# A change to a kernel

A Trainium2 kernel in raw Bass. Each change is traced through the code before it is run; then its result is given, and at the end why.

## The inputs

From the reference program:

~~~python
kernel_name = 'mk_seq_postln_d2_jaxref_r8_15b184'
~~~

The reference program's inputs, by name, type and shape:

~~~text
L0_attn_x: float32 [4, 1024, 128]
L0_attn_Wqkv: float32 [384, 128]
L0_attn_Wout: float32 [128, 128]
L0_ffn_Wg: float32 [8, 128]
L0_ffn_W1: float32 [8, 256, 128]
L0_ffn_W2: float32 [8, 256, 128]
L0_ffn_W3: float32 [8, 128, 256]
L1_attn_w_qkv: float32 [384, 128]
L1_attn_w_out: float32 [128, 128]
L1_attn_b_out: float32 [128]
L1_ffn_rW1: float32 [128, 256]
L1_ffn_rb1: float32 [256]
L1_ffn_rW2: float32 [256, 4]
L1_ffn_rb2: float32 [4]
L1_ffn_We1: float32 [4, 128, 512]
L1_ffn_be1: float32 [4, 512]
L1_ffn_We2: float32 [4, 512, 128]
L1_ffn_be2: float32 [4, 128]
~~~

## The kernel

This version passes the check below. Parts that the changes do not touch are left out, as marked.

~~~python
from contextlib import ExitStack
import numpy as np
import concourse.bass as bass
from concourse import mybir
ALU = mybir.AluOpType
ACT = mybir.ActivationFunctionType
AXX = mybir.AxisListType.X
F32 = mybir.dt.float32
F32R = mybir.dt.float32r
U32 = mybir.dt.uint32
P = 128
B, T, D, H = 4, 1024, 128, 16
DK = D // H
NTOK = B * T
CH = 512
TPC = CH // P
CPB = T // CH
KT = T // P
NT = NTOK // P
HG = 4
G = H // HG
NG = B * G
SLOT = 32
E0, F0 = 8, 256
E1, F1 = 4, 512
NH = E0 * F0 // P
assert NH == E1 * F1 // P
SCALE = float(DK) ** -0.5
# ... lines 29 to 34 stand in the diff
        for kt in range(KT if not causal else (qc + 1) * TPC):
            for hp in range(HG // 2):
                q0 = max(qc * CH, kt * P) if causal else qc * CH
# ... lines 38 to 40 left out
class Layer:
    def __init__(self, n, sem):
        self.n = n
# ... lines 44 to 81 stand in the diff
    def at(self, base):
        self.base, self.n = base, 0
    def link(self, ins, apart=None):
        self.n += 1
        ins.then_inc(self.sem, 1)
        self.eng.wait_ge(self.sem, self.base + self.n)
        if apart is not None:
            self.eng.sem_inc(apart, 1)
def build_program(nc, d, out):
    with ExitStack() as ctx:
        def sb(name, shape, dt=F32):
            return ctx.enter_context(nc.sbuf_tensor(name, shape, dt))
        def sem(name):
            return ctx.enter_context(nc.semaphore(name))
        bank = [ctx.enter_context(nc.psum_tensor(f"bank{i}", [P, CH], F32)) for i in range(4)]
# ... lines 97 to 111 stand in the diff
        w2 = sb("w2", [P, E0, F0])
# ... lines 113 to 119 left out
        we2 = sb("we2", [P, NH, P])
# ... lines 121 to 148 stand in the diff
        mhalf = sb("mhalf", [P, TPC])
# ... lines 150 to 153 left out
        lead = sb("lead", [P, TPC])
# ... lines 155 to 168 stand in the diff
        class Stage:
            def __init__(self, n):
# ... lines 171 to 176 left out
                self.stored = sem(f"st{n}_stored")
                self.done = sem(f"st{n}_done")
                if n == 0:
# ... lines 180 to 185 stand in the diff
                self.gates = sem(f"st{n}_gates")
                self.gates_turned = sem(f"st{n}_gates_turned")
                self.gate_t = sem(f"st{n}_gate_t")
# ... lines 189 to 210 left out
                else:
# ... lines 212 to 228 stand in the diff
            r = slice(SLOT * j, SLOT * j + 3 * DK)
            nc.tensor.matmul(bank[1 + m % 2][:, :], q_st[p][r, qt * P:(qt + 1) * P],
                             k_st[p][r, half * CH:(half + 1) * CH],
                             start=True, stop=True).then_inc(L.smax_ready, 1)
        def pe_turn(pe, L, i, half, job):
            if half == 0:
                pe.wait_ge(L.negmax_ready, i + 1)
            pe.wait_ge(L.spare_free, job + 1)
            for t in range(TPC):
                last = nc.tensor.transpose(bank[3][0:2 * HG, t * P:(t + 1) * P],
                                           negmax2[:, half * TPC + t, :], ident[:, :])
            last.then_inc(L.spare_ready, 1)
# ... lines 241 to 254 stand in the diff
            pe.wait_ge(L.exp_done, i * L.S + s + 1)
            for a in range(2):
                j = 2 * hp + a
                r = slice(SLOT * j, SLOT * j + L.k_rows)
# ... lines 259 to 306 stand in the diff
                for m in range(L.max_jobs):
# ... lines 308 to 337 stand in the diff
                        act.wait_ge(L.aug_loaded[p], 32 * (i // 2 + 1))
                    act_turn(act, L, h, base + h)
        def act_attention(act, L):
# ... lines 341 to 375 stand in the diff
            nc.vector.tensor_reduce(negmax_h[:, qt, j, half:half + 1], bank[1 + m % 2][:, :], AXX, ALU.max,
                                    negate=True).then_inc(L.smax_free, 1)
        def dve_negmax(dve, L, i):
            dve.wait_ge(L.smax_free, NS + (i + 1) * L.max_jobs)
            c = dve_chain[0]
            c.link(nc.vector.tensor_tensor(negmax[:, :, :], negmax_h[:, :, :, 0], negmax_h[:, :, :, 1], ALU.min))
# ... lines 382 to 431 stand in the diff
                    c.at(total + (2 * u + k) * per)
                    dve_round(dve, L, 2 * u + 1 + k, True, True)
                    assert c.n == per
# ... lines 435 to 443 stand in the diff
                for j in range(HG):
                    src = scr[L.n][bass.ds(b, 1), 0:terms, bass.ds(g * HG * DK + j * DK, DK), :]
# ... lines 446 to 454 left out
        def sp_attention(sp, L):
# ... lines 456 to 460 left out
                sp_load_aug(sp, L, 1, 1)
# ... lines 462 to 484 stand in the diff
            return last
# ... lines 486 to 493 left out
        def sp_store_halves(sp, st, n, c, b, hh):
            sp.wait_ge(st.halves_lo, 2 * (c + 1))
            sp.wait_ge(st.halves_hi, 2 * (c + 1))
            for a, scr, order in ((0, q_scr, "hhll" if n == 0 else "hhl"), (1, k_scr, "hlhl" if n == 0 else "hlh")):
# ... lines 498 to 504 stand in the diff
                ins = nc.vector.bn_stats(st6[:, t, :], x[:, t, :])
# ... lines 506 to 546 left out
        YPC = [HPC, HPC + 1]
# ... lines 548 to 555 stand in the diff
                for t in range(TPC):
                    last = nc.tensor.matmul(bank[1][:, t * 8:t * 8 + 8], xt[0][:, t * P:(t + 1) * P], wg[:, :],
# ... lines 558 to 584 left out
            if layer == 0:
                pe.wait_ge(st.norm2, c + 1)
                pe_turn_tiles(bank[3], xs[1]).then_inc(st.xt2_turned, 1)
# ... lines 588 to 593 stand in the diff
                act.wait_ge(st.h_ready, c * (HPC + 1) + 1)
                for f in range(2):
                    last = nc.scalar.activation(rh[:, f, :], hbank[f], ACT.Gelu, bias=rb1[:, f:f + 1])
# ... lines 597 to 618 left out
            nc.scalar.activation(y_sb[:, :], bank[0][:, :], ACT.Copy).then_inc(st.y_saved, 1)
            if layer == 0:
                act.wait_ge(st.xt2_turned, c + 1)
# ... lines 622 to 629 stand in the diff
                ch.link(nc.vector.tensor_copy(sc8[:, :, :], bank[1][:, 0:TPC * 8].rearrange("p (t e) -> p t e", e=8)), apart)
# ... lines 631 to 663 left out
        def dve_rope_halves(dve, st, c, hh):
            dve.wait_ge(st.qkv_ready, c + 1)
            for a in range(2):
                nc.vector.tensor_tensor(rot[2 * a][:, :], hbank[2 * a], rope_a[:, hh * CH:(hh + 1) * CH], ALU.mult)
                nc.vector.tensor_tensor(rot[2 * a + 1][:, :], hbank[2 * a + 1], rope_b[:, hh * CH:(hh + 1) * CH],
                                        ALU.mult).then_inc(st.rot_done, 1)
        def dve_end_stage(dve, st, c, layer, hh, tile):
            ch = dve_chain[0]
# ... lines 672 to 681 stand in the diff
            dve.wait_ge(st.gbc_saved, NS + (c + 1) * n_e)
# ... lines 683 to 700 left out
            if layer == 0:
# ... lines 702 to 705 left out
                nc.vector.tensor_copy(v_all[:, bass.ds(tile, TPC), :],
# ... lines 707 to 713 stand in the diff
            pool_rstd(pool, pc, st.stats2, st.rstd2, c + 1)
# ... lines 715 to 720 left out
        def _(sp):
            for t, name in CONSTS:
                sp.dma_start(t[tuple(slice(None) for _ in t.shape)], d[name]).then_inc(const_loaded, 16)
            sp.dma_start(x_tm[:, :, :], x_tiles).then_inc(const_loaded, 16)
            for t, name in WEIGHTS:
# ... lines 726 to 732 stand in the diff
                                 gate_bc[:, 0, :]).then_inc(ones_stored, 16)
            sp.wait_ge(ones_stored, 16 * 2 * B)
            st = stages[0]
            with sp.Fori(0, B) as b:
                for hh in range(2):
                    c = 2 * b + hh
                    sp.wait_ge(st.x_turned, c + 1)
                    sp.dma_start(xs[0][:, :, :], x_tiles[:, bass.ds(c * TPC, TPC), :]).then_inc(st.x_in, 16)
# ... lines 741 to 746 stand in the diff
                    c = 2 * b + hh
# ... lines 748 to 754 left out
            with sp.Fori(0, 2 * B) as c:
                sp.wait_ge(st.norm2, c + 1)
                sp.dma_start(out_tiles[:, bass.ds(c * TPC, TPC), :], xs[1][:, :, :]).then_inc(st.stored, 16)
                sp.wait_ge(st.stored, 16 * (c + 1))
                sp.sem_inc(st.done, 1)
# ... lines 760 to 767 stand in the diff
            pc = Chain(pool, stages[1].pool_chain)
            with pool.Fori(0, 2 * B) as c:
# ... lines 770 to 776 stand in the diff
                pc.at(2 * c)
                pool_end_stage(pool, pc, stages[2], c, 1)
        @block.scalar
        def _(act):
            act.wait_ge(const_loaded, ALL_CONSTS)
            st = stages[0]
            with act.Fori(0, 2 * B) as c:
                act.wait_ge(st.x_turned, c + 2)
                nc.scalar.activation(xt[0][:, :], bank[3][:, :], ACT.Copy).then_inc(st.xt_ready, 1)
# ... lines 786 to 792 stand in the diff
                act_end_stage(act, stages[1], c, 0, 0)
# ... lines 794 to 797 left out
# ... lines 798 to 807 stand in the diff
                dve.sem_inc(st.done, 1)
            dve.sem_inc(stages[1].u_done, NS)
# ... lines 810 to 822 stand in the diff
                dve.wait_ge(st.stored, STORES[0] * (c + 1))
                dve.wait_ge(st.v_saved, c + 1)
# ... lines 825 to 831 stand in the diff
                    c = 2 * b + hh
                    ch.at(c * LINKS[0])
# ... lines 834 to 840 stand in the diff
                ch.at(1 + c * LINKS[1])
                dve_end_stage(dve, stages[2], c, 1, 0, c * TPC)
                assert ch.n == LINKS[1], ch.n
# ... lines 844 to 850 stand in the diff
                pe_turn_tiles(bank[3], xs[0]).then_inc(st.x_turned, 1)
# ... lines 852 to 859 left out
            pe.wait_ge(stages[1].done, 2 * B + 1)
# ... lines 861 to 877 stand in the diff
        er[e, e] = 1
    o["expert_row"] = er
    o["iota8"] = np.tile(np.arange(E0, dtype=f), (P, 1))
# ... lines 881 to 887 left out
    ang = np.outer(np.arange(T, dtype=f), inv).astype(f)
# ... lines 889 to 898 stand in the diff
# ... lines 899 to 919 left out
~~~

## The check

Each version is built for the chip and then run in the instruction-level simulator with its race detector on. The run must end, and the outputs must be finite and agree with the reference within bounds. A version can fail by a data race, a semaphore race, a deadlock, NaN or inf, wrong values, a read of memory that it has not written, or a refusal by the build. The simulator fills memory that was never written with NaN and refuses most reads of bytes that still belong to an earlier tile.

## Change 1, to the kernel above

~~~diff
--- before.py
+++ after.py
@@ -29,6 +29,10 @@
 CLIP = 10.0
 EPS = 1e-5
 NS = 2
+NP = 4
+AHEAD = 3
+VW = P + SLOT
+LO = 16
 def steps_of(causal):
     out = []
     for qc in range(CPB):
@@ -44,38 +48,55 @@
         self.causal = n == 0
         self.steps = steps_of(self.causal)
         self.S = len(self.steps)
+        assert self.S % NP == 0 and self.S % NS == 0
         self.last = [s for s, x in enumerate(self.steps) if x[5]]
         self.k_rows = 4 * DK if self.causal else 3 * DK + 2
-        first1 = self.last[0] + 1
-        self.norm_prev, self.proj_prev = 2, 5
-        self.norm_0, self.proj_0 = first1 + 2, first1 + 5
-        self.turn = [] if self.causal else [27, 28]
-        self.jobs0 = 2 + len(self.turn)
-        self.jobs = 4 + len(self.turn)
+        self.hi_on = ["dve" if self.causal and s % 4 == 1 else "act" for s in range(self.S)]
+        self.lo_on = ["pool" if (s % 4 == 3 if self.causal else s % 2 == 1) else "dve" for s in range(self.S)]
+        self.norm_prev, self.norm_0 = 2, self.last[0] + 3
+        self.max_from = 2
+        self.turn = [] if self.causal else [24, 25]
+        self.jobs0 = 1 + len(self.turn)
+        self.jobs = 2 + len(self.turn)
         self.max_jobs = 0 if self.causal else KT * HG * 2
+        self.v_used = [max(s for s, x in enumerate(self.steps) if x[1] == kt) for kt in range(KT)]
         self.stacks_loaded = [sem(f"l{n}_stacks_loaded{p}") for p in range(2)]
-        self.aug_loaded = [sem(f"l{n}_aug_loaded{p}") for p in range(2)]
         self.v_staged = sem(f"l{n}_v_staged")
         self.scores_ready = sem(f"l{n}_scores_ready")
         self.exp_done = sem(f"l{n}_exp_done")
-        self.clip_done = sem(f"l{n}_clip_done")
+        self.act_hi = sem(f"l{n}_act_hi")
+        self.dve_hi = sem(f"l{n}_dve_hi") if self.causal else None
+        self.dve_lo = sem(f"l{n}_dve_lo")
+        self.pool_lo = sem(f"l{n}_pool_lo")
         self.pv_done = sem(f"l{n}_pv_done")
         self.o_free = sem(f"l{n}_o_free")
         self.o_saved = sem(f"l{n}_o_saved")
-        self.on_ready = sem(f"l{n}_on_ready")
         self.spare_ready = sem(f"l{n}_spare_ready")
         self.spare_free = sem(f"l{n}_spare_free")
-        self.smax_ready = sem(f"l{n}_smax_ready")
-        self.smax_free = sem(f"l{n}_smax_free")
-        self.negmax_ready = sem(f"l{n}_negmax_ready")
-        self.turned = sem(f"l{n}_turned")
         self.chain = sem(f"l{n}_chain")
+        self.normed = sem(f"l{n}_normed")
+        if self.causal:
+            self.clip_done = sem(f"l{n}_clip_done")
+        else:
+            self.aug_loaded = [sem(f"l{n}_aug_loaded{p}") for p in range(2)]
+            self.smax_ready = sem(f"l{n}_smax_ready")
+            self.smax_free = sem(f"l{n}_smax_free")
+            self.negmax_ready = sem(f"l{n}_negmax_ready")
     def spare_base(self, i):
         return self.jobs0 + len(self.turn) + self.jobs * (i - 1)
     def max_jobs_at(self, s):
-        if self.causal or s < 4:
+        if self.causal or s < self.max_from:
             return range(0)
-        return range(min(3 * (s - 4), self.max_jobs), min(3 * (s - 3), self.max_jobs))
+        k = s - self.max_from
+        return range(min(3 * k, self.max_jobs), min(3 * (k + 1), self.max_jobs))
+    def count(self, on, who, i, s):
+        return i * on.count(who) + on[:s + 1].count(who)
+    def around(self, i, s, prev, nxt):
+        if s < 0:
+            return (i - 1, s + self.S) if prev else None
+        if s >= self.S:
+            return (i + 1, s - self.S) if nxt else None
+        return i, s
 class Chain:
     def __init__(self, eng, sem):
         self.eng, self.sem, self.base, self.n = eng, sem, 0, 0
@@ -97,15 +118,12 @@
         score = [ctx.enter_context(nc.psum_tensor(f"score{i}", [P, 2, CH], F32)) for i in range(NS)]
         hbank = [score[0][:, 0, :], score[0][:, 1, :], score[1][:, 0, :], score[1][:, 1, :]]
         ident = sb("ident", [P, P])
-        den_pick = sb("den_pick", [P, P])
         tri = sb("tri", [P, P])
         expert_row = sb("expert_row", [E0, E0, P])
         iota8 = sb("iota8", [P, E0])
         w_qkv0 = sb("w_qkv0", [P, 3, P])
         w_qkv1 = sb("w_qkv1", [P, 5, P])
-        w_o = [sb(f"w_o{n}", [P, G, P]) for n in range(2)]
-        rope_a = sb("rope_a", [P, T])
-        rope_b = sb("rope_b", [P, T])
+        w_o = [sb(f"w_o{n}", [P, D]) for n in range(2)]
         b_o1 = sb("b_o1", [P, D])
         wg = sb("wg", [P, E0])
         w1 = sb("w1", [P, E0, F0])
@@ -121,28 +139,43 @@
         be2 = sb("be2", [E1, D])
         x_tm = sb("x_tm", [P, NT, D])
         v_all = sb("v_all", [P, NT, D])
-        k_st = [sb(f"k_st{p}", [P, T], F32R) for p in range(2)]
-        q_st = [sb(f"q_st{p}", [P, T], F32R) for p in range(2)]
-        v_st = [sb(f"v_st{p}", [P, KT, HG, SLOT]) for p in range(2)]
-        probs = [sb(f"probs{p}", [P, 2, CH]) for p in range(NS)]
-        o_sb = sb("o_sb", [P, CH])
-        o_rcp = sb("o_rcp", [P, CH])
-        o_n = sb("o_n", [P, CH])
-        negmax_h = sb("negmax_h", [P, KT, HG, 2])
-        negmax = sb("negmax", [P, KT, HG])
-        negmax2 = sb("negmax2", [P, KT, 2 * HG])
-        negmax_t = sb("negmax_t", [2 * HG, T], F32R)
-        xs = [sb(f"xs{i}", [P, TPC, D]) for i in range(2)]
-        xt = [sb(f"xt{i}", [P, CH]) for i in range(2)]
-        gate_bc = sb("gate_bc", [P, E0, CH])
-        act_s = [sb(f"act_s{i}", [P, CH]) for i in range(2)]
-        lin_u = [sb(f"lin_u{i}", [P, CH]) for i in range(2)]
-        hid = [sb(f"hid{i}", [P, CH]) for i in range(2)]
-        y_sb = sb("y_sb", [P, CH])
-        res = sb("res", [P, TPC, D])
-        rot = [sb(f"rot{i}", [P, CH]) for i in range(4)]
-        qk_hi = [sb(f"qk_hi{i}", [P, CH], F32R) for i in range(2)]
-        qk_lo = [sb(f"qk_lo{i}", [P, CH], F32R) for i in range(2)]
+        o_tm = sb("o_tm", [P, NT, D])
+        v_st_shape = [P, KT, HG * VW]
+        with ExitStack() as overlay:
+            def osb(name, shape, dt=F32):
+                return overlay.enter_context(nc.sbuf_tensor(name, shape, dt))
+            k_st = [osb(f"k_st{p}", [P, T], F32R) for p in range(2)]
+            q_st = [osb(f"q_st{p}", [P, T], F32R) for p in range(2)]
+            v_st = osb("v_st", v_st_shape, F32R)
+            probs = [osb(f"probs{p}", [P, 2, CH]) for p in range(NP)]
+            p_hi = [osb(f"p_hi{p}", [P, 2, CH], F32R) for p in range(NP)]
+            p_lo = [osb(f"p_lo{p}", [P, 2, CH], F32R) for p in range(NP)]
+            o_sb = osb("o_sb", [P, CH])
+            o_lo = osb("o_lo", [P, TPC, HG, DK])
+            o_sum = osb("o_sum", [P, TPC, HG, DK])
+            o_rcp = osb("o_rcp", [P, TPC, HG])
+            negmax_h = osb("negmax_h", [P, KT, HG, 2])
+            negmax = osb("negmax", [P, KT, HG])
+            negmax2 = osb("negmax2", [P, KT, 2 * HG])
+            negmax_t = osb("negmax_t", [2 * HG, T], F32R)
+        with ExitStack() as overlay:
+            xs = [osb(f"xs{i}", [P, TPC, D]) for i in range(2)]
+            xt = [osb(f"xt{i}", [P, CH]) for i in range(2)]
+            os_ = osb("os_", [P, TPC, D])
+            ot = osb("ot", [P, CH])
+            rope_a = osb("rope_a", [P, T])
+            rope_b = osb("rope_b", [P, T])
+            gate_bc = osb("gate_bc", [P, E0, CH])
+            act_s = [osb(f"act_s{i}", [P, CH]) for i in range(2)]
+            lin_u = [osb(f"lin_u{i}", [P, CH]) for i in range(2)]
+            hid = [osb(f"hid{i}", [P, CH]) for i in range(2)]
+            y_sb = osb("y_sb", [P, CH])
+            res = osb("res", [P, TPC, D])
+            rot = [osb(f"rot{i}", [P, CH]) for i in range(4)]
+            qk_hi = [osb(f"qk_hi{i}", [P, CH]) for i in range(2)]
+            qk_lo = [osb(f"qk_lo{i}", [P, CH]) for i in range(2)]
+            rh = osb("rh", [P, 2, CH])
+            gate_t = osb("gate_t", [E0, CH])
         st6 = sb("st6", [P, TPC, 6])
         mv = sb("mv", [P, TPC, 2])
         rstd = sb("rstd", [P, TPC])
@@ -155,14 +188,14 @@
         e_sm = sb("e_sm", [P, TPC, E1])
         p12 = sb("p12", [P, 2, TPC])
         gts = sb("gts", [P, 2, TPC, 8])
-        gate_t = sb("gate_t", [E0, CH])
-        rh = sb("rh", [P, 2, CH])
         q_scr = [nc.dram_tensor(f"q_scr{n}", [B, 4, P, T], F32, kind="Internal").ap() for n in range(2)]
         k_scr = [nc.dram_tensor(f"k_scr{n}", [B, 4, P, T], F32, kind="Internal").ap() for n in range(2)]
         const_loaded = sem("const_loaded")
         w_loaded = sem("w_loaded")
         fills = sem("fills")
         apart = sem("apart")
+        v_upper = sem("v_upper")
+        FILLS = 2
         apart_pool = sem("apart_pool")
         ones_stored = sem("ones_stored")
         layers = [Layer(n, sem) for n in range(2)]
@@ -180,6 +213,10 @@
                     self.x_in = sem("st0_x_in")
                     return
                 self.norm = sem(f"st{n}_norm")
+                self.o_in = sem(f"st{n}_o_in")
+                self.o_turned = sem(f"st{n}_o_turned")
+                self.ot_ready = sem(f"st{n}_ot_ready")
+                self.o_proj = sem(f"st{n}_o_proj")
                 self.router_in = sem(f"st{n}_router_in")
                 self.gate_pre = sem(f"st{n}_gate_pre")
                 self.gate_exp = sem(f"st{n}_gate_exp")
@@ -212,17 +249,19 @@
                     self.rh_ready = sem("st2_rh_ready")
         stages = [Stage(n) for n in range(3)]
         block = ctx.enter_context(nc.Block())
-        CONSTS = [(ident, "ident"), (den_pick, "den_pick"), (tri, "tri"), (expert_row, "expert_row"),
+        CONSTS = [(ident, "ident"), (tri, "tri"), (expert_row, "expert_row"),
                   (iota8, "iota8"), (w_qkv0, "w_qkv0"), (w_o[0], "w_o0"), (w_o[1], "w_o1")]
-        WEIGHTS = [(w_qkv1, "w_qkv1"), (rope_a, "rope_a"), (rope_b, "rope_b"), (wg, "wg"), (w1, "w1"),
+        WEIGHTS = [(w_qkv1, "w_qkv1"), (wg, "wg"), (w1, "w1"),
                    (w2, "w2"), (w3, "w3"), (rw1, "rw1"), (rb1, "rb1"), (rw2, "rw2"), (we1, "we1"),
                    (be1, "be1"), (we2, "we2"), (be2, "be2")]
         ALL_CONSTS = 16 * (len(CONSTS) + 1)
-        ALL_W = 16 * (len(WEIGHTS) + 2)
+        ALL_W = 16 * (len(WEIGHTS) + 4)
         x_tiles = d["x"].rearrange("(t p) c -> p t c", p=P)
         out_tiles = out.rearrange("(t p) c -> p t c", p=P)
         def bg(i):
             return i // G, i % G
+        def o_bank(L, qc):
+            return bank[qc] if L.causal else bank[0]
         def pe_max_job(pe, L, i, p, m):
             qt, j, half = m // (HG * 2), m // 2 % HG, m % 2
             pe.wait_ge(L.smax_free, i * L.max_jobs + m + 1)
@@ -241,14 +280,8 @@
         def pe_norm(pe, L, chunk, job):
             pe.wait_ge(L.o_saved, chunk + 1)
             pe.wait_ge(L.spare_free, job + 1)
-            nc.tensor.matmul(bank[3][:, :], den_pick[:, :], o_sb[:, :], start=True,
-                             stop=True).then_inc(L.spare_ready, 1)
-        def pe_proj(pe, L, chunk, job, g):
-            pe.wait_ge(L.on_ready, chunk + 1)
-            pe.wait_ge(L.spare_free, job + 1)
-            for t in range(TPC):
-                last = nc.tensor.matmul(bank[3][:, t * P:(t + 1) * P], o_n[:, t * P:(t + 1) * P],
-                                        w_o[L.n][:, g, :], start=True, stop=True)
+            for t in range(TPC):
+                last = nc.tensor.transpose(bank[3][:, t * P:(t + 1) * P], o_sb[:, t * P:(t + 1) * P], ident[:, :])
             last.then_inc(L.spare_ready, 1)
         def pe_scores(pe, L, i, p, s):
             qc, kt, hp, q0, w, _ = L.steps[s]
@@ -259,48 +292,51 @@
                 last = nc.tensor.matmul(score[s % NS][:, a, 0:w], k_st[p][r, kt * P:(kt + 1) * P],
                                         q_st[p][r, q0:q0 + w], start=True, stop=True)
             last.then_inc(L.scores_ready, 1)
-        def pe_round(pe, L, i, p, prev, nxt):
-            b, g = bg(i)
+        def pe_loaded(pe, L, i, p):
             if L.causal:
                 pe.wait_ge(L.stacks_loaded[p], 16 * 2 * HG * (i // 2 + 1))
             else:
                 pe.wait_ge(L.aug_loaded[p], 16 * 2 * (i // 2 + 1))
-            pe.wait_ge(L.v_staged, i + 1)
-            job = 0 if prev else None
+        def pe_values(pe, L, i, s):
+            qc, kt, hp, q0, w, last_step = L.steps[s]
+            if L.hi_on[s] == "act":
+                pe.wait_ge(L.act_hi, L.count(L.hi_on, "act", i, s))
+            lo = L.dve_lo if L.lo_on[s] == "dve" else L.pool_lo
+            pe.wait_ge(lo, L.count(L.lo_on, L.lo_on[s], i, s))
+            if hp == 0 and L.steps.index([x for x in L.steps if x[1] == kt][0]) == s:
+                pe.wait_ge(L.v_staged, KT * i + kt + 1)
+            if kt == 0 and hp == 0:
+                pe.wait_ge(L.o_free, CPB * i + qc + 1)
+            for a in range(2):
+                j = 2 * hp + a
+                for k, half in enumerate((p_hi, p_lo)):
+                    last = nc.tensor.matmul(o_bank(L, qc)[:, q0 - qc * CH:q0 - qc * CH + w],
+                                            v_st[:, kt, j * P:(j + 1) * P], half[s % NP][:, a, 0:w],
+                                            start=(kt == 0 and j == 0 and k == 0),
+                                            stop=(last_step and a == 1 and k == 1))
+            last.then_inc(L.pv_done, 1)
+        def pe_round(pe, L, i, p, prev, nxt):
             base = L.spare_base(i) if prev else len(L.turn)
-            pe_scores(pe, L, i, p, 0)
-            for s, (qc, kt, hp, q0, w, last_step) in enumerate(L.steps):
-                if s + 1 < L.S:
-                    pe_scores(pe, L, i, p, s + 1)
-                if L.causal:
-                    pe.wait_ge(L.clip_done, i * L.S + s + 1)
-                else:
-                    pe.wait_ge(L.exp_done, NS + i * L.S + s + 1)
-                if kt == 0 and hp == 0:
-                    pe.wait_ge(L.o_free, CPB * i + qc + 1)
-                for a in range(2):
-                    j = 2 * hp + a
-                    last = nc.tensor.matmul(bank[0][SLOT * j:SLOT * (j + 1), q0 - qc * CH:q0 - qc * CH + w],
-                                            v_st[p][:, kt, j, :], probs[s % NS][:, a, 0:w],
-                                            start=(kt == 0), stop=(s + 2 > L.last[qc]))
-                last.then_inc(L.pv_done, 1)
+            n0 = 1 if prev else 0
+            for s in range(L.S):
+                ahead = L.around(i, s + AHEAD, prev, nxt)
+                if ahead:
+                    if ahead[1] == 0:
+                        pe_loaded(pe, L, ahead[0], 1 - p)
+                    pe_scores(pe, L, ahead[0], p if s + AHEAD < L.S else 1 - p, ahead[1])
+                pe_values(pe, L, i, s)
                 if nxt:
-                    if s == 4 and not L.causal:
+                    if s == L.max_from and not L.causal:
                         pe.wait_ge(L.stacks_loaded[1 - p], 16 * 2 * HG * ((i + 1) // 2 + 1))
                     for m in L.max_jobs_at(s):
                         pe_max_job(pe, L, i + 1, 1 - p, m)
-                n0 = 2 if prev else 0
                 if prev and s == L.norm_prev:
                     pe_norm(pe, L, CPB * i - 1, base)
-                if prev and s == L.proj_prev:
-                    pe_proj(pe, L, CPB * i - 1, base + 1, (i - 1) % G)
                 if s == L.norm_0:
                     pe_norm(pe, L, CPB * i, base + n0)
-                if s == L.proj_0:
-                    pe_proj(pe, L, CPB * i, base + n0 + 1, g)
                 if nxt and s in L.turn:
                     h = L.turn.index(s)
-                    pe_turn(pe, L, i + 1, h, base + n0 + 2 + h)
+                    pe_turn(pe, L, i + 1, h, base + n0 + 1 + h)
         def pe_attention(pe, L):
             pe.wait_ge(L.stacks_loaded[0], 16 * 2 * HG)
             if not L.causal:
@@ -308,30 +344,46 @@
                     pe_max_job(pe, L, 0, 0, m)
                 for h in range(2):
                     pe_turn(pe, L, 0, h, h)
+            pe_loaded(pe, L, 0, 0)
+            for s in range(AHEAD):
+                pe_scores(pe, L, 0, 0, s)
             pe_round(pe, L, 0, 0, False, True)
             with pe.Fori(0, NG // 2 - 1) as u:
                 pe_round(pe, L, 2 * u + 1, 1, True, True)
                 pe_round(pe, L, 2 * u + 2, 0, True, True)
             pe_round(pe, L, NG - 1, 1, True, False)
-            end = L.spare_base(NG - 1) + 4
-            pe_norm(pe, L, CPB * NG - 1, end)
-            pe_proj(pe, L, CPB * NG - 1, end + 1, G - 1)
+            pe_norm(pe, L, CPB * NG - 1, L.spare_base(NG - 1) + 2)
         def act_exp(act, L, i, s):
             w = L.steps[s][4]
             act.wait_ge(L.scores_ready, i * L.S + s + 1)
             act.wait_ge(L.pv_done, i * L.S + s + 1)
-            nc.scalar.activation(probs[s % NS][:, :, 0:w], score[s % NS][:, :, 0:w], ACT.Exp,
+            nc.scalar.activation(probs[s % NP][:, :, 0:w], score[s % NS][:, :, 0:w], ACT.Exp,
                                  scale=SCALE).then_inc(L.exp_done, 1)
+        def wait_probs(eng, L, i, s):
+            if L.causal:
+                eng.wait_ge(L.clip_done, i * L.S + s + 1)
+            else:
+                eng.wait_ge(L.exp_done, NS + i * L.S + s + 1)
+        def act_hi(act, L, i, s):
+            if L.hi_on[s] != "act":
+                return
+            w = L.steps[s][4]
+            wait_probs(act, L, i, s)
+            nc.scalar.activation(p_hi[s % NP][:, :, 0:w], probs[s % NP][:, :, 0:w],
+                                 ACT.Copy).then_inc(L.act_hi, 1)
         def act_turn(act, L, half, job):
             act.wait_ge(L.spare_ready, job + 1)
             nc.scalar.activation(negmax_t[:, half * CH:(half + 1) * CH], bank[3][0:2 * HG, :],
                                  ACT.Copy).then_inc(L.spare_free, 1)
         def act_round(act, L, i, p, prev, nxt):
-            base = (L.spare_base(i) + 4) if prev else len(L.turn) + 2
-            act_exp(act, L, i, 0)
+            base = (L.spare_base(i) + 2) if prev else len(L.turn) + 1
             for s in range(L.S):
-                if s + 1 < L.S:
-                    act_exp(act, L, i, s + 1)
+                ahead = L.around(i, s + AHEAD, prev, nxt)
+                if ahead:
+                    act_exp(act, L, *ahead)
+                ahead = L.around(i, s + AHEAD - (1 if L.causal else 0), prev, nxt)
+                if ahead:
+                    act_hi(act, L, *ahead)
                 if nxt and s in L.turn:
                     h = L.turn.index(s)
                     if h == 0:
@@ -341,35 +393,53 @@
             if not L.causal:
                 act_turn(act, L, 0, 0)
                 act_turn(act, L, 1, 1)
+            for s in range(AHEAD):
+                act_exp(act, L, 0, s)
+                if not L.causal or s < AHEAD - 1:
+                    act_hi(act, L, 0, s)
             act_round(act, L, 0, 0, False, True)
             with act.Fori(0, NG // 2 - 1) as u:
                 act_round(act, L, 2 * u + 1, 1, True, True)
                 act_round(act, L, 2 * u + 2, 0, True, True)
             act_round(act, L, NG - 1, 1, True, False)
+        dve_chain = [None]
         def dve_clip(dve, L, i, s):
             qc, kt, hp, q0, w, _ = L.steps[s]
             dve.wait_ge(L.exp_done, NS + i * L.S + s + 1)
-            e = probs[s % NS]
-            diagonal = q0 == kt * P
+            e = probs[s % NP]
             ins = nc.vector.tensor_scalar(e[:, :, 0:w], e[:, :, 0:w], float(np.exp(-CLIP)),
                                           float(np.exp(CLIP)), ALU.max, ALU.min)
-            if diagonal:
+            if q0 == kt * P:
                 dve_chain[0].link(ins)
                 ins = nc.vector.tensor_tensor(e[:, :, 0:P], e[:, :, 0:P],
                                               tri[:, None, :].broadcast_to([P, 2, P]), ALU.mult)
             ins.then_inc(L.clip_done, 1)
-        dve_chain = [None]
-        def dve_norm(dve, L, chunk, job):
+        def dve_hi(dve, L, i, s):
+            if L.hi_on[s] != "dve":
+                return
+            w = L.steps[s][4]
+            wait_probs(dve, L, i, s)
+            nc.vector.tensor_copy(p_hi[s % NP][:, :, 0:w], probs[s % NP][:, :, 0:w]).then_inc(L.dve_hi, 1)
+        def lower_half(eng, engine, L, i, s, who, done):
+            if L.lo_on[s] != who:
+                return
+            w = L.steps[s][4]
+            hi_done = L.act_hi if L.hi_on[s] == "act" else L.dve_hi
+            eng.wait_ge(hi_done, L.count(L.hi_on, L.hi_on[s], i, s))
+            engine.tensor_tensor(p_lo[s % NP][:, :, 0:w], probs[s % NP][:, :, 0:w],
+                                 p_hi[s % NP][:, :, 0:w].bitcast(F32), ALU.subtract).then_inc(done, 1)
+        def dve_norm(dve, L, job, tile, g):
+            c = dve_chain[0]
+            turned = bank[3][:, :].rearrange("p (t j c) -> p t j c", t=TPC, j=HG)
             dve.wait_ge(L.spare_ready, job + 1)
-            dve_chain[0].link(nc.vector.reciprocal(o_rcp[:, :], bank[3][:, :]))
+            nc.vector.reciprocal(o_rcp[:, :, :], turned[:, :, :, DK])
+            c.link(nc.vector.tensor_copy(o_lo[:, :, :, :], turned[:, :, :, LO:LO + DK]))
+            c.link(nc.vector.tensor_tensor(o_sum[:, :, :, :], turned[:, :, :, 0:DK], o_lo[:, :, :, :], ALU.add))
             dve.sem_inc(L.spare_free, 1)
-            dve.wait_ge(L.o_saved, chunk + 1)
-            nc.vector.tensor_tensor(o_n[:, :], o_sb[:, :], o_rcp[:, :], ALU.mult).then_inc(L.on_ready, 1)
-        def dve_proj(dve, L, job, tile):
-            dve.wait_ge(L.spare_ready, job + 1)
-            xv = x_tm[:, bass.ds(tile, TPC), :]
-            nc.vector.tensor_tensor(xv, xv, bank[3][:, :].rearrange("p (t c) -> p t c", c=D),
-                                    ALU.add).then_inc(L.spare_free, 1)
+            dst = o_tm[:, bass.ds(tile, TPC), bass.ds(g * HG * DK, HG * DK)].rearrange("p t (j c) -> p t j c", c=DK)
+            nc.vector.tensor_tensor(dst, o_sum[:, :, :, :],
+                                    o_rcp[:, :, :, None].broadcast_to([P, TPC, HG, DK]),
+                                    ALU.mult).then_inc(L.normed, 1)
         def dve_max_job(dve, L, i, m):
             qt, j, half = m // (HG * 2), m // 2 % HG, m % 2
             dve.wait_ge(L.smax_ready, i * L.max_jobs + m + 1)
@@ -382,50 +452,53 @@
             c.link(nc.vector.tensor_copy(negmax2[:, :, 0:HG].bitcast(F32R), negmax[:, :, :]))
             nc.vector.tensor_tensor(negmax2[:, :, HG:2 * HG].bitcast(F32R), negmax[:, :, :],
                                     negmax2[:, :, 0:HG], ALU.subtract).then_inc(L.negmax_ready, 1)
+        def clips(L, steps):
+            return sum(L.causal and L.steps[s][3] == L.steps[s][1] * P for s in steps)
         def links(L, prev, nxt):
-            n = (1 if prev else 0) + 1 + (2 if nxt and not L.causal else 0)
-            return n + (sum(x[3] == x[1] * P for x in L.steps) if L.causal else 0)
+            n = 2 * (1 + prev) + (2 if nxt and not L.causal else 0)
+            return n + clips(L, range(0 if nxt else AHEAD, L.S))
         def dve_round(dve, L, i, prev, nxt):
             b, g = bg(i)
             base = L.spare_base(i) if prev else len(L.turn)
-            n0 = 2 if prev else 0
-            if L.causal:
-                dve_clip(dve, L, i, 0)
+            n0 = 1 if prev else 0
             for s, (qc, kt, hp, q0, w, last_step) in enumerate(L.steps):
-                if L.causal and s + 1 < L.S:
-                    dve_clip(dve, L, i, s + 1)
+                ahead = L.around(i, s + AHEAD, prev, nxt)
+                if ahead:
+                    if L.causal:
+                        dve_clip(dve, L, *ahead)
+                    dve_hi(dve, L, *ahead)
+                ahead = L.around(i, s + AHEAD - 1, prev, nxt)
+                if ahead:
+                    lower_half(dve, nc.vector, L, *ahead, "dve", L.dve_lo)
                 if last_step:
-                    dve.wait_ge(L.pv_done, NS + i * L.S + s + 1)
-                    if qc == 1 or prev:
-                        dve.wait_ge(L.on_ready, CPB * i + qc)
-                    nc.vector.tensor_copy(o_sb[:, :], bank[0][:, :]).then_inc(L.o_saved, 1)
+                    dve.wait_ge(L.pv_done, NP + i * L.S + s + 1)
+                    nc.vector.tensor_copy(o_sb[:, :], o_bank(L, qc)[:, :]).then_inc(L.o_saved, 1)
                     dve.wait_ge(L.o_saved, CPB * i + qc + 1)
                     dve.sem_inc(L.o_free, 1)
                 if nxt:
                     for m in L.max_jobs_at(s):
                         dve_max_job(dve, L, i + 1, m)
-                    if not L.causal and s == 26:
-                        dve_negmax(dve, L, i + 1)
+                        if m == L.max_jobs - 1:
+                            dve_negmax(dve, L, i + 1)
                 if prev and s == L.norm_prev:
-                    dve_norm(dve, L, CPB * i - 1, base)
-                if prev and s == L.proj_prev:
-                    dve_proj(dve, L, base + 1, ((i - 1) // G) * KT + TPC)
+                    pb, pg = bg(i - 1)
+                    dve_norm(dve, L, base, pb * KT + TPC, pg)
                 if s == L.norm_0:
-                    dve_norm(dve, L, CPB * i, base + n0)
-                if s == L.proj_0:
-                    dve_proj(dve, L, base + n0 + 1, b * KT)
+                    dve_norm(dve, L, base + n0, b * KT, g)
         def dve_attention(dve, L):
             c = dve_chain[0] = Chain(dve, L.chain)
-            total = 0
             if not L.causal:
                 for m in range(L.max_jobs):
                     dve_max_job(dve, L, 0, m)
                 dve_negmax(dve, L, 0)
-                total = 2
-            c.at(total)
+            for s in range(AHEAD):
+                if L.causal:
+                    dve_clip(dve, L, 0, s)
+                dve_hi(dve, L, 0, s)
+                if s < AHEAD - 1:
+                    lower_half(dve, nc.vector, L, 0, s, "dve", L.dve_lo)
             dve_round(dve, L, 0, False, True)
-            total += links(L, False, True)
-            assert c.base + c.n == total
+            total = c.n
             per = links(L, True, True)
             with dve.Fori(0, NG // 2 - 1) as u:
                 for k in range(2):
@@ -435,9 +508,41 @@
             total += (NG - 2) * per
             c.at(total)
             dve_round(dve, L, NG - 1, True, False)
-            end = L.spare_base(NG - 1) + 4
-            dve_norm(dve, L, CPB * NG - 1, end)
-            dve_proj(dve, L, end + 1, (B - 1) * KT + TPC)
+            dve_norm(dve, L, L.spare_base(NG - 1) + 2, (B - 1) * KT + TPC, G - 1)
+        def pool_stage_v(pool, L, i, kt):
+            b, g = bg(i)
+            src = v_all[:, bass.ds(b * KT + kt, 1), bass.ds(g * HG * DK, HG * DK)].rearrange(
+                "p t (j c) -> p (t j) c", c=DK)
+            dst = v_st[:, kt, :].rearrange("p (j c) -> p j c", c=VW)
+            nc.gpsimd.tensor_copy(dst[:, :, 0:DK], src).then_inc(v_upper, 1)
+            pool.wait_ge(v_upper, L.n * NG * KT + KT * i + kt + 1)
+            nc.gpsimd.tensor_tensor(dst[:, :, LO:LO + DK], src, dst[:, :, 0:DK].bitcast(F32),
+                                    ALU.subtract).then_inc(L.v_staged, 1)
+        def pool_round(pool, L, i, prev, nxt):
+            for s in range(L.S):
+                ahead = L.around(i, s + AHEAD - 1, prev, nxt)
+                if ahead:
+                    lower_half(pool, nc.gpsimd, L, *ahead, "pool", L.pool_lo)
+                if nxt:
+                    for kt in range(KT):
+                        if L.v_used[kt] == s - 1 or (s == L.S - 1 and L.v_used[kt] == s):
+                            pool.wait_ge(L.pv_done, NP + i * L.S + L.v_used[kt] + 1)
+                            pool_stage_v(pool, L, i + 1, kt)
+        def pool_attention(pool, L):
+            nc.gpsimd.memset(v_st[:, :, :].bitcast(F32), 0.0).then_inc(fills, 1)
+            pool.wait_ge(fills, FILLS + 2 * L.n + 1)
+            nc.gpsimd.memset(v_st[:, :, :].bitcast(F32).rearrange("p t (j c) -> p t j c", c=VW)[:, :, :, DK:DK + 1],
+                             1.0).then_inc(fills, 1)
+            pool.wait_ge(fills, FILLS + 2 * L.n + 2)
+            for kt in range(KT):
+                pool_stage_v(pool, L, 0, kt)
+            for s in range(AHEAD - 1):
+                lower_half(pool, nc.gpsimd, L, 0, s, "pool", L.pool_lo)
+            pool_round(pool, L, 0, False, True)
+            with pool.Fori(0, NG // 2 - 1) as u:
+                pool_round(pool, L, 2 * u + 1, True, True)
+                pool_round(pool, L, 2 * u + 2, True, True)
+            pool_round(pool, L, NG - 1, True, False)
         def sp_load_stacks(sp, L, i, p):
             b, g = bg(i)
             for scr, st, terms in ((k_scr, k_st, 4), (q_scr, q_st, 4 if L.causal else 3)):
@@ -462,23 +567,10 @@
             with sp.Fori(0, NG // 2 - 1) as u:
                 for k in range(2):
                     i = 2 * u + 2 + k
-                    sp.wait_ge(L.pv_done, NS + (i - 1) * L.S)
+                    sp.wait_ge(L.scores_ready, (i - 1) * L.S)
                     sp_load_stacks(sp, L, i, k)
                     if not L.causal:
                         sp_load_aug(sp, L, i, k)
-        def pool_attention(pool, L):
-            for i in range(2):
-                nc.gpsimd.tensor_copy(v_st[i][:, :, :, 0:DK],
-                                      v_all[:, 0:KT, i * HG * DK:(i + 1) * HG * DK].rearrange(
-                                          "p t (j c) -> p t j c", c=DK)).then_inc(L.v_staged, 1)
-            with pool.Fori(0, NG // 2 - 1) as u:
-                for k in range(2):
-                    i = 2 * u + 2 + k
-                    pool.wait_ge(L.pv_done, NS + (i - 1) * L.S)
-                    b, g = bg(i)
-                    nc.gpsimd.tensor_copy(v_st[k][:, :, :, 0:DK],
-                                          v_all[:, bass.ds(b * KT, KT), bass.ds(g * HG * DK, HG * DK)].rearrange(
-                                              "p t (j c) -> p t j c", c=DK)).then_inc(L.v_staged, 1)
         def pe_turn_tiles(dst, src):
             for t in range(TPC):
                 last = nc.tensor.transpose(dst[:, t * P:(t + 1) * P], src[:, t, :], ident[:, :])
@@ -498,7 +590,7 @@
                 for t, what in enumerate(order):
                     src = qk_hi[a] if what == "h" else qk_lo[a]
                     dst = scr[n][bass.ds(b, 1), t, :, hh * CH:(hh + 1) * CH].rearrange("b c n -> (b c) n")
-                    sp.dma_start(dst, src[:, :].bitcast(F32)).then_inc(st.stored, 16)
+                    sp.dma_start(dst, src[:, :]).then_inc(st.stored, 16)
         STORES = [8 * 16, 6 * 16]
         def dve_layernorm(dve, c_, x, o, pool_wait, pool_sig, val):
             for t in range(TPC):
@@ -548,8 +640,14 @@
         def experts(layer):
             return E0 if layer == 0 else E1
         def pe_end_stage(pe, st, c, layer, hh):
+            pe.wait_ge(st.o_in, c + 1)
+            pe_turn_tiles(bank[3], os_).then_inc(st.o_turned, 1)
+            pe.wait_ge(st.ot_ready, c + 1)
+            for t in range(TPC):
+                last = nc.tensor.matmul(bank[2][:, t * P:(t + 1) * P], ot[:, t * P:(t + 1) * P], w_o[layer][:, :],
+                                        start=True, stop=True)
+            last.then_inc(st.o_proj, 1)
             pe.wait_ge(st.norm, c + 1)
-            pe.wait_ge(st.done, c + 1)
             pe_turn_tiles(bank[3], xs[0]).then_inc(st.x_turned, 1)
             pe.wait_ge(st.xt_ready, c + 1)
             if layer == 0:
@@ -588,6 +686,8 @@
                 pe.wait_ge(st.xt2_ready, c + 1)
                 pe_qkv(pe, st, c, w_qkv1, xt[1], True)
         def act_end_stage(act, st, c, layer, hh):
+            act.wait_ge(st.o_turned, c + 1)
+            nc.scalar.activation(ot[:, :], bank[3][:, :], ACT.Copy).then_inc(st.ot_ready, 1)
             act.wait_ge(st.x_turned, c + 1)
             nc.scalar.activation(xt[0][:, :], bank[3][:, :], ACT.Copy).then_inc(st.xt_ready, 1)
             if layer == 1:
@@ -622,8 +722,8 @@
                 nc.scalar.activation(xt[1][:, :], bank[3][:, :], ACT.Copy).then_inc(st.xt2_ready, 1)
                 for a in range(2):
                     act.wait_ge(st.rot_sum, 2 * c + a + 1)
-                    nc.scalar.activation(qk_hi[a][:, :], rot[2 * a][:, :], ACT.Copy).then_inc(st.halves_hi, 1)
-        LINKS = [12, 14]
+                    nc.scalar.activation(qk_hi[a][:, :].bitcast(F32R), rot[2 * a][:, :], ACT.Copy).then_inc(st.halves_hi, 1)
+        LINKS = [12, 15]
         def dve_gates(dve, ch, st, c, layer):
             dve.wait_ge(st.router_in, c + 1)
             if layer == 0:
@@ -672,10 +772,14 @@
             dve.wait_ge(st.done, c + 1)
             xv = x_tm[:, bass.ds(tile, TPC), :]
             dve.sem_inc(apart, 1)
+            nc.vector.tensor_copy(os_[:, :, :], o_tm[:, bass.ds(tile, TPC), :]).then_inc(st.o_in, 1)
+            dve.wait_ge(st.o_proj, c + 1)
+            dve.sem_inc(apart, 1)
+            ch.link(nc.vector.tensor_tensor(res[:, :, :], xv, bank[2][:, :].rearrange("p (t c) -> p t c", c=D),
+                                            ALU.add))
             if layer == 1:
-                ch.link(nc.vector.tensor_tensor(res[:, :, :], xv, b_o1[:, None, :].broadcast_to([P, TPC, D]), ALU.add))
-            else:
-                ch.link(nc.vector.tensor_copy(res[:, :, :], xv))
+                ch.link(nc.vector.tensor_tensor(res[:, :, :], res[:, :, :],
+                                                b_o1[:, None, :].broadcast_to([P, TPC, D]), ALU.add))
             dve_layernorm(dve, ch, res, xs[0], st.stats, st.rstd, c + 1).then_inc(st.norm, 1)
             dve_gates(dve, ch, st, c, layer)
             n_e = experts(layer)
@@ -707,7 +811,7 @@
                                       bank[0][:, :].rearrange("p (t c) -> p t c", c=D)).then_inc(st.v_saved, 1)
                 for a in range(2):
                     dve.wait_ge(st.halves_hi, 2 * c + a + 1)
-                    nc.vector.tensor_tensor(qk_lo[a][:, :], rot[2 * a][:, :], qk_hi[a][:, :].bitcast(F32),
+                    nc.vector.tensor_tensor(qk_lo[a][:, :].bitcast(F32R), rot[2 * a][:, :], qk_hi[a][:, :],
                                             ALU.subtract).then_inc(st.halves_lo, 1)
         def pool_end_stage(pool, pc, st, c, layer):
             pool_rstd(pool, pc, st.stats, st.rstd, c + 1)
@@ -726,7 +830,7 @@
                 sp.dma_start(t[tuple(slice(None) for _ in t.shape)], d[name]).then_inc(w_loaded, 16)
             sp.dma_start(b_o1[:, :], d["b_o1"].broadcast_to([P, D])).then_inc(w_loaded, 16)
             sp.dma_start(rb2[:, :], d["rb2"].broadcast_to([P, E1])).then_inc(w_loaded, 16)
-            sp.wait_ge(fills, 4)
+            sp.wait_ge(fills, FILLS)
             for b in range(B):
                 for hh in range(2):
                     sp.dma_start(k_scr[1][b, 3, :, hh * CH:(hh + 1) * CH],
@@ -741,6 +845,9 @@
                     sp_store_halves(sp, st, 0, c, b, hh)
             sp.wait_ge(st.stored, STORES[0] * 2 * B)
             sp_attention(sp, layers[0])
+            sp.wait_ge(layers[0].normed, CPB * NG)
+            sp.dma_start(rope_a[:, :], d["rope_a"]).then_inc(w_loaded, 16)
+            sp.dma_start(rope_b[:, :], d["rope_b"]).then_inc(w_loaded, 16)
             st = stages[1]
             with sp.Fori(0, B) as b:
                 for hh in range(2):
@@ -760,8 +867,6 @@
         @block.gpsimd
         def _(pool):
             nc.gpsimd.memset(gate_bc[:, 0, :], 1.0).then_inc(fills, 1)
-            for p in range(2):
-                nc.gpsimd.memset(v_st[p][:, :, :, :], 1.0).then_inc(fills, 1)
             nc.gpsimd.memset(mhalf[:, :], -0.5).then_inc(fills, 1)
             pool.wait_ge(stages[0].v_saved, 2 * B)
             pool_attention(pool, layers[0])
@@ -770,7 +875,6 @@
                 pc.at(2 * c)
                 pool_end_stage(pool, pc, stages[1], c, 0)
             pool.wait_ge(stages[1].v_saved, 2 * B)
-            pool.wait_ge(layers[0].pv_done, NS + NG * layers[0].S)
             pool_attention(pool, layers[1])
             pc = Chain(pool, stages[2].pool_chain)
             with pool.Fori(0, 2 * B) as c:
@@ -786,7 +890,7 @@
                 act.wait_ge(st.qkv_ready, c + 1)
                 act.wait_ge(st.done, c + 1)
                 for a in range(2):
-                    nc.scalar.activation(qk_hi[a][:, :], hbank[a], ACT.Copy).then_inc(st.halves_hi, 1)
+                    nc.scalar.activation(qk_hi[a][:, :].bitcast(F32R), hbank[a], ACT.Copy).then_inc(st.halves_hi, 1)
             act_attention(act, layers[0])
             act.wait_ge(w_loaded, ALL_W)
             with act.Fori(0, 2 * B) as c:
@@ -798,10 +902,10 @@
         def _(dve):
             for L in layers:
                 dve.sem_inc(L.exp_done, NS)
-                dve.sem_inc(L.pv_done, NS)
+                dve.sem_inc(L.pv_done, NP)
                 dve.sem_inc(L.o_free, 1)
                 dve.sem_inc(L.spare_free, 1)
-                dve.sem_inc(L.smax_free, NS)
+            dve.sem_inc(layers[1].smax_free, NS)
             for st in stages[1:]:
                 dve.sem_inc(st.s_done, NS)
                 dve.sem_inc(st.gbc_saved, NS)
@@ -810,13 +914,13 @@
             dve.sem_inc(stages[0].x_turned, 1)
             dve.sem_inc(stages[0].done, 1)
             dve.wait_ge(const_loaded, ALL_CONSTS)
-            dve.wait_ge(fills, 4)
+            dve.wait_ge(fills, FILLS)
             st = stages[0]
             with dve.Fori(0, 2 * B) as c:
                 dve.wait_ge(st.qkv_ready, c + 1)
                 for a in range(2):
                     dve.wait_ge(st.halves_hi, 2 * c + a + 1)
-                    nc.vector.tensor_tensor(qk_lo[a][:, :], hbank[a], qk_hi[a][:, :].bitcast(F32),
+                    nc.vector.tensor_tensor(qk_lo[a][:, :].bitcast(F32R), hbank[a], qk_hi[a][:, :],
                                             ALU.subtract).then_inc(st.halves_lo, 1)
                 nc.vector.tensor_copy(v_all[:, bass.ds(c * TPC, TPC), :],
                                       bank[0][:, :].rearrange("p (t c) -> p t c", c=D)).then_inc(st.v_saved, 1)
@@ -825,7 +929,7 @@
                 dve.sem_inc(st.done, 1)
             dve_attention(dve, layers[0])
             dve.wait_ge(w_loaded, ALL_W)
-            dve.wait_ge(layers[0].spare_free, 1 + layers[0].spare_base(NG - 1) + 6)
+            dve.wait_ge(layers[0].normed, CPB * NG)
             ch = dve_chain[0] = Chain(dve, stages[1].chain)
             with dve.Fori(0, B) as b:
                 for hh in range(2):
@@ -834,7 +938,7 @@
                     dve_end_stage(dve, stages[1], c, 0, hh, c * TPC)
                     assert ch.n == LINKS[0], ch.n
             dve_attention(dve, layers[1])
-            dve.wait_ge(layers[1].spare_free, 1 + layers[1].spare_base(NG - 1) + 6)
+            dve.wait_ge(layers[1].normed, CPB * NG)
             ch = dve_chain[0] = Chain(dve, stages[2].chain)
             ch.link(nc.vector.memset(sc8[:, :, E1:8], -1.0))
             with dve.Fori(0, 2 * B) as c:
@@ -844,7 +948,7 @@
         @block.tensor
         def _(pe):
             pe.wait_ge(const_loaded, ALL_CONSTS)
-            pe.wait_ge(fills, 4)
+            pe.wait_ge(fills, FILLS)
             st = stages[0]
             with pe.Fori(0, 2 * B) as c:
                 pe.wait_ge(st.x_in, 16 * (c + 1))
@@ -861,17 +965,13 @@
             pe_attention(pe, layers[1])
             with pe.Fori(0, 2 * B) as c:
                 pe_end_stage(pe, stages[2], c, 1, 0)
-_IN_NAMES = ["x", "ident", "den_pick", "tri", "expert_row", "iota8", "w_qkv0", "w_qkv1", "w_o0", "w_o1", "rope_a",
+_IN_NAMES = ["x", "ident", "tri", "expert_row", "iota8", "w_qkv0", "w_qkv1", "w_o0", "w_o1", "rope_a",
              "rope_b", "b_o1", "wg", "w1", "w2", "w3", "rw1", "rb1", "rw2", "rb2", "we1", "be1", "we2", "be2"]
 def _layout(i):
     f = np.float32
     a = {k: np.asarray(v) for k, v in i.items()}
     c = np.ascontiguousarray
     o = {"x": a["L0_attn_x"].reshape(NTOK, D), "ident": np.eye(P, dtype=f)}
-    den = np.zeros((P, P), f)
-    for j in range(HG):
-        den[SLOT * j + DK, SLOT * j:SLOT * (j + 1)] = 1
-    o["den_pick"] = den
     o["tri"] = np.triu(np.ones((P, P), f))
     er = np.zeros((E0, E0, P), f)
     for e in range(E0):
@@ -889,10 +989,8 @@
     cos, sin = np.cos(ang).astype(f).T, np.sin(ang).astype(f).T
     o["rope_a"] = c(np.tile(np.concatenate([cos, sin]), (H, 1)))
     o["rope_b"] = c(np.tile(np.concatenate([-sin, cos]), (H, 1)))
-    for n, name in ((0, "L0_attn_Wout"), (1, "L1_attn_w_out")):
-        wo = np.zeros((HG, SLOT, G, D), f)
-        wo[:, 0:DK] = a[name].reshape(D, G, HG, DK).transpose(2, 3, 1, 0)
-        o[f"w_o{n}"] = wo.reshape(P, G, D)
+    o["w_o0"] = c(a["L0_attn_Wout"].T)
+    o["w_o1"] = c(a["L1_attn_w_out"].T)
     o["b_o1"] = a["L1_attn_b_out"].reshape(1, D)
     o["wg"] = c(a["L0_ffn_Wg"].T)
     o["w1"] = c(a["L0_ffn_W1"].transpose(2, 0, 1))
~~~

### Trace

1. Hunks, in order.
 - Constants: NP=4, AHEAD=3, VW=160, LO=16.
 - Layer: split `act_hi`/`dve_hi`/`dve_lo`/`pool_lo` semaphores, `normed`, new job counts.
 - SBUF: `den_pick` goes; `w_o` becomes [P,D]; `o_tm` is added; two `with ExitStack() as overlay` blocks hold attention and stage buffers; `st6`, `mv`, `rstd`, `mhalf`, `lead` and others are still made by `sb` after them.
 - Stage: `o_in`, `o_turned`, `ot_ready`, `o_proj`.
 - PE/ACT/DVE/Pool attention: hi/lo F32R probabilities, one `v_st`, scores three steps ahead, output projection moved into the end stage (bank 2, bank 3).
 - DMA: rope loaded after layer 0; the addend in ALL_W from 2 to 4; FILLS=2.
 - Host layout: `w_o`, no `den_pick`.

2. Steps and jobs. DK = 128/16 = 8. Causal S = 8+16 = 24, last[0]=7, norm_0=10. Non-causal S = 32, last[0]=15, norm_0=18. Both divide by 4. Non-causal jobs in round 0: turns 0 and 1, norm 2, turns 3 and 4; `spare_base(1)` = 3+2 = 5. Middle rounds use four jobs: base, +1, +2, +3. Round 15 has base 61 and jobs 61, 62; the tail uses 61+2 = 63. `act_turn` base is 5+2 = 7, equal to PE's base+n0+1. The counts agree.

3. Do the max jobs finish before the turns? There are 64 jobs, three per step from s=2; s=23 handles only job 63, `dve_negmax` follows there, and PE turns at 24. Closed.

4. Score and probability slots. `pe_scores` with two slots needs exp of s-2; at loop step s PE issues s+3, which needs exp(s+1). `act_exp` waits `pv_done >= i*S+s+1`; with the NP=4 seed that is values of s-4, the previous user of `probs[s % NP]`. exp(s+3) therefore needs values(s-1), issued one step earlier. DVE at step s clips s+3 and subtracts s+2; ACT at step s produces hi(s+2) after exp(s+3). No cycle appears at s=0, at 12 or at S-1, where `around` maps to round i+1.

5. Does PE miss a wait on `dve_hi`? When hi is on DVE (s%4==1 causal), lo is on DVE too and `lower_half` waits `dve_hi` before its subtract; PE waits `dve_lo`, so hi is covered.

6. V layout. Block j begins at 160j; the stationary window begins at 128j, so the block sits at 32j inside it: 0, 32, 64, 96. Hi fills columns 0..7, the one is at column 8, lo fills 16..23, so LO does not cover the one. The windows contain no other block's data. `start` is set once per chunk on a full 512-column write, since kt=0 gives q0=qc*CH; later narrower matmuls add. The Trainium skill's rule on `first_mm` covering a bank is met with one group per bank.

7. Restaging. Pool writes slice kt after `pv_done` of `v_used[kt]` (causal 9,11,...,23; non-causal 17,...,31). PE waits `KT*i+kt+1` at first use. kt=7 is taken at s=S-1, when its values need only lo already made. `v_upper` counts 128 per layer, matching `L.n*NG*KT`. `fills` reaches 3 and 4 in layer 0, 5 and 6 in layer 1, as waited.

8. End stage. `os_` is copied, PE transposes to bank 3, ACT copies to `ot`, PE projects into bank 2, DVE adds. PE's removed wait on `st.done` is replaced through `dve.wait_ge(st.done, c + 1)` before `o_in`. LINKS: layer 0 still has one residual link, 12; layer 1 has two, 15.

9. Overlay between the two groups. Offsets in KiB for attention: k_st 0-8, q_st 8-16, v_st 16-36, probs 36-52, p_hi 52-68, p_lo 68-84, then o_sb. For stages: xs 0-4, xt 4-8, os_ 8-10, ot 10-12, ropes 12-20, gate_bc 20-36, act_s/lin_u/hid/y_sb/res 36-52, rot 52-60, qk halves 60-68, rh and gate_t 68-74. Does the rope DMA overwrite live q_st or v_st? `sp.wait_ge(layers[0].normed, CPB * NG)` follows the last values, so it does not. In layer 1 Pool's memset of v_st follows `stages[1].v_saved`, which follows the rope reads needed by the halves. Closed as far as printed.

10. What address do the tensors after the overlays get? `osb` enters the tensor in `overlay`, and leaving that `with` deallocates it; the second group overlays the first only because of this. Then `st6 = sb("st6", [P, TPC, 6])` is entered in `ctx`, after the second overlay has also been left. The space from offset 0 of the overlay is free again. By the same mechanism `st6` takes its bytes 0..95, `mv` the next 32, `rstd` the next 16, and `mhalf`, `lead`, `gts` and their neighbours follow. These printed ones are a few hundred bytes, well inside `xs[0]` (2 KiB) and `k_st[0]` (4 KiB). Nothing printed reserves the larger overlay before `st6`. In the old version every tensor stayed in `ctx`, so this aliasing is new.

11. Consequences by time. Start: Pool writes `mhalf` = -0.5 and SP waits `fills` >= 2. Stage 0: `sp.dma_start(xs[0][:, :, :], ...)` replaces those bytes with x, an ordered overwrite. Layer 0: `k_st[0]` replaces them again. Stage 1, c=0: DVE's `bn_stats` fills `st6`, and Pool is signalled for `rstd`; the constant set by the only `mhalf` memset is already gone, so the next use reads key data. `dve_layernorm(dve, ch, res, xs[0], ...)` then writes `xs[0]` tile by tile. Tile t=0 is bytes 0..511, which hold `mv` and `rstd` for every tile.

12. Is that only an ordered overwrite? The body of the normalisation after `bn_stats` is left out. Its job requires the t=1 write to use mean and `rstd` of tile 1, just overwritten by the t=0 write on the same DVE queue. No wait was ever needed between the tiles, since they were separate buffers. The Trainium skill's VectorE page says the DRAIN does not make a same-engine read-after-write safe without a semaphore. A write and a following dependent read would thus be unordered. If the left-out lines happen to wait, values are wrong anyway.

13. Remaining places. `qk_hi` stored as F32 and written through an F32R view keeps bytes legal for the DMA. GpSimd touches only SBUF in the new work; bank 3 reads are on DVE and ACT with one PSUM input each. `o_rcp` has no own link, but two later DVE links stand before its reader.

14. Weighing. The attention pipeline closes; the allocation order does not. Small statistics and the `mhalf` constant are expected to lie inside `xs[0]` and `k_st[0]`. The first thing met should be the unordered overwrite in the first stage-1 layernorm, reported as a data race; wrong values from the lost `mhalf` rank second. The doubt lies in the allocator's behaviour and the unseen layernorm lines.

Verdict before the run: it fails with a data race (chance of passing: 24 in 100).

### Result

The version read memory that it had not written, or went out of bounds.

~~~text
RuntimeError: Attempt to read data for sbuf tensor mhalf (id: 85) accessed memory that's potentially conflicting with
  - k_st0 (line 146, 
~~~

## Trying a fix

Step 10 found it: `mhalf`, made by `sb` after both overlays were left, shares bytes with `k_st0` (`k_st[0]`); the cut message names that pair. One reservation of the larger group's 93888 bytes per partition, ahead of `st6`, moves every later tensor clear, including those in left-out lines.

~~~diff
--- before.py
+++ after.py
@@ -177,4 +177,5 @@
             rh = osb("rh", [P, 2, CH])
             gate_t = osb("gate_t", [E0, CH])
+        overlay_room = sb("overlay_room", [P, 23 * 1024])
         st6 = sb("st6", [P, TPC, 6])
         mv = sb("mv", [P, TPC, 2])
~~~

The new tensor holds 94208 bytes, 320 more than the attention group and about 18 KiB more than the stage group, so nothing allocated later can fall inside either. It is never read or written. Together with the printed weights this needs less SBUF than the old layout. The overlay's handovers close as printed, but stages 1 and 2 and layer 1 may still hide a second fault in left-out lines. Chance of passing: 76 in 100.

The patched version passed the check.

The run confirms that keeping the overlay's range reserved cures the fault; the patched version was not run on a chip. The groups still share space, and only 320 of the reserved bytes serve neither group. That left-out lines hold later tensors was assumed. The literal `23 * 1024` is sized by hand: a group of more than 94208 bytes per partition must raise it, or later tensors share bytes with that group again. The check needed no other edit.

## Why change 1 failed

The deciding rule comes from the check: most reads of bytes that still belong to an earlier tile are refused. Here the earlier tile is `k_st[0]`, allocated before `mhalf` and written after it. The first reader is likely `pool_rstd` in stage 1; its body is left out. Before the change every buffer stayed in `ctx` to the end, so nothing could be given the constant's bytes. A chip would be harmed too: by the code, the constant is gone and key data would be read in its place (not run).

The trace in hindsight. Steps 10 and 11 reach the cause. Step 14 goes wrong, and step 12 is not shown by the printed lines. Step 12 builds a race on tile-by-tile writes to `xs[0]` whose lines are not all printed, and adds "values are wrong anyway". Step 14 ranks that race first, without checking order.

`pool_rstd(pool, pc, st.stats, st.rstd, c + 1)` likely supplies `rstd` to the layernorm, so a read of `mhalf` there comes before any normalised write to `xs[0]`. The check also says that most such reads are refused, and the message shows this one refused, so the lost constant meant a refused read, not the "wrong values" that step 14 put second. The patched version lacks the supposed race, since `mv` and `rstd` no longer share bytes with `xs[0]`, and the failing run ended at the refused read, so neither run tests it.

In step 4, `hi(s+2)` holds for the causal layer alone: in the other layer ACT makes hi of s+3 at step s, since `act_round` takes 1 off `AHEAD` only if `L.causal`.

On recounting, jobs 61 to 63 in step 2, the 128 `v_upper` increments per layer in step 7 and the overlay offsets in step 9 hold.

To carry over. When buffers move into a scoped overlay, check that every tensor whose contents must survive writes to the overlay's buffers has space apart from them, for example by allocating it before the scope opens or by reserving the overlay's range, above all for constants written once. Where such a constant is overwritten, place its first read in time before ranking other faults.
